# A change to a kernel

A Trainium2 kernel in raw Bass. Each change is traced through the code before it is run; then its result is given, and at the end why.

## The inputs

From the reference program:

~~~python
kernel_name = 'mk_adaln_ffn_d2_seqx_r4_bd82c9'
~~~

The reference program's inputs, by name, type and shape:

~~~text
x: float32 [64, 64, 1024]
cond_128: float32 [64, 128]
fside_S_0: float32 [64]
L0_cond_weight: float32 [64, 16, 9]
L0_cond_c_weight: float32 [64, 128]
L0_ffn_W_base: float32 [1024, 1024]
L0_ffn_b_base: float32 [1024]
L0_ffn_W_router: float32 [8, 1024]
L0_ffn_lora_A: float32 [8, 16, 1024]
L0_ffn_lora_B: float32 [8, 1024, 16]
L1_cond_W0: float32 [128, 128]
L1_cond_b0: float32 [128]
L1_cond_W1: float32 [128, 128]
L1_cond_b1: float32 [128]
L1_cond_W2: float32 [128, 8]
L1_cond_b2: float32 [8]
L1_cond_weight: float32 [8, 64, 64, 1]
L1_cond_bias_k: float32 [8, 64]
L1_ffn_W_base: float32 [1024, 1024]
L1_ffn_b_base: float32 [1024]
L1_ffn_W_gate: float32 [8, 1024]
L1_ffn_W_thr: float32 [1024]
L1_ffn_b_thr: float32 [1]
L1_ffn_A_w: float32 [8, 16, 1024]
L1_ffn_B_w: float32 [8, 1024, 16]
~~~

## The kernel

This version passes the check below.

~~~python
from contextlib import ExitStack
import concourse.bass as bass
from concourse import mybir
F32 = mybir.dt.float32
F16 = mybir.dt.float16
ALU = mybir.AluOpType
ACT = mybir.ActivationFunctionType
AX = mybir.AxisListType
P = 128
NB, CH, L = 64, 64, 1024
D = CH * 2
TILES = NB // 2
KT = L // P
PH = 8
NGRP, CG, TAPS = 4, 16, 9
NNG = 2 * NGRP
BLK = L // PH + 1
BLKP = BLK + 1
EXP, RANK = 8, 16
ER = EXP * RANK
CD, HID, NK = 128, 128, 8
HALF = L // 2
G0W, G1W = ER + EXP, ER + EXP + 1
WROW = 1168
STAGES = 4
S_CONV = 4.0
S_W = 1024.0
S_AGG = 64.0
S_HW = 2.0 / S_W
PSUM0 = 1.0 / (S_CONV * S_W)
PSUM1 = 1.0 / S_W
TINY = 1.1754944e-38
MAX_THR = 0.125
def wait(eng, sem, n):
    if isinstance(n, int) and n <= 0:
        return
    eng.wait_ge(sem, n)
class Step:
    def __init__(self, j, off, known=None):
        self.j, self.off, self.known = j, off, known
    def tile(self, d=0):
        return self.known[self.off + d] if self.known else self.j * 2 + self.off + d
    def pair(self, d=0):
        return self.j + (self.off + d) // 2
    def slot(self, d=0):
        return (self.off + d) % 2
    def there(self, d=0):
        return self.known is not None or 0 <= self.tile(d) < TILES
    def is_tile(self, n, d=0):
        return self.known is None and self.tile(d) == n
def pipeline(eng, body, loop_to, reach):
    for j in (-1, 0, 1):
        for off in (0, 1):
            body(Step(j, off))
    with eng.Fori(2, loop_to) as j:
        known = {n: j * 2 + n for n in range(reach[0], reach[1] + 1)}
        for count in known.values():
            eng.compute_val(count)
        for off in (0, 1):
            body(Step(j, off, known))
    for j in range(loop_to, TILES // 2 + 1):
        for off in (0, 1):
            body(Step(j, off))
def adaln_ffn(nc, x, cond_t, fside, conv_w, w_l0, lora_b0, b_l0, mlp_w, mlp_b2, kern_w, kern_b,
              w_l1, lora_b1, b_l1, b_thr, out):
    with ExitStack() as ctx:
        def sb(name, shape, dt=F32, stack=ctx):
            return stack.enter_context(nc.sbuf_tensor(name, shape, dt))
        def sem(name):
            return ctx.enter_context(nc.semaphore(name))
        w0 = sb("w0", [P, KT, 2, WROW], F16)
        bh = [sb(f"b{i}h", [P, L], F16) for i in range(2)]
        bl = [sb(f"b{i}l", [P, L], F16) for i in range(2)]
        toep_h = sb("toep_h", [P, 2 * PH, CH], F16)
        toep_l = sb("toep_l", [P, 2 * PH, CH], F16)
        ctxb = sb("ctxb", [P, NB * CH])
        aggb = sb("aggb", [P, NB * CH])
        agg_t = sb("agg_t", [P, TILES, CH])
        row16 = sb("row16", [P, 2, CH], F16)
        brow = [sb(f"brow{i}", [P, L]) for i in range(2)]
        ident = sb("ident", [P, P])
        sel = sb("sel", [P, NB], F16)
        tie = sb("tie", [P, EXP, EXP])
        bthr = sb("bthr", [P, 1])
        nthr = sb("nthr", [P, 1])
        x_in = sb("x_in", [P, 2, L])
        xb_all = sb("xb_all", [P, 2 * L])
        xb = xb_all[:, :].rearrange("p (s l) -> p s l", s=2)
        xs = sb("xs", [P, 2, PH, 2, BLKP], F16)
        xp = sb("xp", [P, 2, NNG, 2, BLKP], F16)
        act32 = sb("act32", [P, KT, D])
        yh = sb("yh", [P, KT, D], F16)
        yl = sb("yl", [P, KT, D], F16)
        zh = sb("zh", [P, KT, D], F16)
        zl = sb("zl", [P, KT, D], F16)
        x1 = sb("x1", [P, 2, L])
        x1h = sb("x1h", [P, L], F16)
        x1l = sb("x1l", [P, L], F16)
        aggh = sb("aggh", [P, D], F16)
        aggl = sb("aggl", [P, D], F16)
        stage = sb("stage", [P, STAGES - 1, WROW])
        lg = sb("lg", [P, EXP + 1])
        nmax = sb("nmax", [P, 1])
        ex = sb("ex", [P, EXP])
        dif = sb("dif", [P, EXP, EXP])
        gtm = sb("gtm", [P, EXP, EXP])
        rank = sb("rank", [P, EXP])
        wsel = sb("wsel", [P, EXP])
        wsum = sb("wsum", [P, 2])
        wden = sb("wden", [P, 1])
        winv = sb("winv", [P, 2])
        thr = sb("thr", [P, 1])
        hw = sb("hw", [P, ER])
        hwh = sb("hwh", [P, D], F16)
        hwl = sb("hwl", [P, D], F16)
        with ExitStack() as pre:
            kw = sb("kw", [NK, CH, CH], F32, pre)
            kb = sb("kb", [NK, CH], F32, pre)
            cond = sb("cond", [CD, NB + CH], F32, pre)
            embt, cwt = cond[:, 0:NB], cond[:, NB:NB + CH]
            fsb = sb("fsb", [NB, CH], F32, pre)
            row32 = sb("row32", [NB, 2, CH], F32, pre)
            mlp = sb("mlp", [HID, 2 * HID + NK + 2], F32, pre)
            mw0, mw1, mw2 = mlp[:, 0:HID], mlp[:, HID:2 * HID], mlp[:, 2 * HID:2 * HID + NK]
            mb0, mb1 = (mlp[:, c:c + 1] for c in (2 * HID + NK, 2 * HID + NK + 1))
            mb2 = sb("mb2", [NB, NK], F32, pre)
            h1 = sb("h1", [HID, NB], F32, pre)
            h2 = sb("h2", [HID, NB], F32, pre)
            alg = sb("alg", [NB, NK], F32, pre)
            anm = sb("anm", [NB, 1], F32, pre)
            aex = sb("aex", [NB, NK], F32, pre)
            asum = sb("asum", [NB, 1], F32, pre)
            ainv = sb("ainv", [NB, 1], F32, pre)
            att = sb("att", [NB, NK], F32, pre)
            attt = sb("attt", [NK, NB], F32, pre)
        w1 = sb("w1", [P, KT, 2, WROW], F16)
        toep = x1[:, 0, :].rearrange("p (c o) -> p c o", o=CH)
        acc = [ctx.enter_context(nc.psum_tensor(f"acc{i}", [P, L], F32)) for i in range(2)]
        mix = ctx.enter_context(nc.psum_tensor("mix", [P, L], F32))
        gat = ctx.enter_context(nc.psum_tensor("gat", [P, HALF], F32))
        hwt = ctx.enter_context(nc.psum_tensor("hwt", [P, HALF], F32))
        s_zero = sem("s_zero")
        s_const = sem("s_const")
        s_toep = sem("s_toep")
        s_cond = sem("s_cond")
        s_mlp = sem("s_mlp")
        s_kern = sem("s_kern")
        s_rows = sem("s_rows")
        s_nthr = sem("s_nthr")
        s_toep_h = sem("s_toep_h")
        s_toep_l = sem("s_toep_l")
        s_row_mm = sem("s_row_mm")
        s_row = sem("s_row")
        s_bcast = sem("s_bcast")
        s_bcast_out = sem("s_bcast_out")
        s_mlp_mm = sem("s_mlp_mm")
        s_mlp_act = sem("s_mlp_act")
        s_mlp_dve = sem("s_mlp_dve")
        s_agg = sem("s_agg")
        s_agg_out = sem("s_agg_out")
        s_first = [sem(f"s_first{i}") for i in range(STAGES)]
        s_stage = [sem(f"s_stage{i}") for i in range(STAGES)]
        s_split_h = sem("s_split_h")
        s_split_l = sem("s_split_l")
        s_x = [sem(f"s_xin{i}") for i in range(2)]
        s_xh = sem("s_xh")
        s_xl = sem("s_xl")
        s_xp = [sem(f"s_xp{i}") for i in range(2)]
        s_xb = sem("s_xb")
        s_conv = sem("s_conv")
        s_y32 = sem("s_y32")
        s_yh = sem("s_yh")
        s_yl = sem("s_yl")
        s_g = [sem("s_g0"), sem("s_g1")]
        s_lg = [sem("s_lg0"), sem("s_lg1")]
        s_ex = [sem("s_ex0"), sem("s_ex1")]
        s_dve = sem("s_dve")
        s_hw = [sem("s_hw0"), sem("s_hw1")]
        s_ht = [sem("s_ht0"), sem("s_ht1")]
        s_hth = [sem("s_hth0"), sem("s_hth1")]
        s_htl = [sem("s_htl0"), sem("s_htl1")]
        s_acc = [sem("s_acc0"), sem("s_acc1")]
        s_x1 = sem("s_x1")
        s_x1h = sem("s_x1h")
        s_x1l = sem("s_x1l")
        s_x1b = sem("s_x1b")
        s_aggh = sem("s_aggh")
        s_aggl = sem("s_aggl")
        s_z = sem("s_z")
        s_z32 = sem("s_z32")
        s_zh = sem("s_zh")
        s_zl = sem("s_zl")
        s_o = sem("s_o")
        s_out = [sem(f"s_out{i}") for i in range(2)]
        def weights(src, dst, width):
            return [(src[:, k, :], dst[:, k, 0, 0:width], dst[:, k, 1, 0:width], width) for k in range(KT)]
        lora = [(b, bh[i][:, :], bl[i][:, :], L) for i, b in enumerate((lora_b0, lora_b1))]
        first, second = weights(w_l0, w0, L + G0W), weights(w_l1, w1, L + G1W)
        pieces = first + lora[:1] + second[5:] + lora[1:] + second[:5]
        LAYER0 = KT + 1
        CLEAR = LAYER0 + 4
        slots = [n % STAGES if n < LAYER0 else (n + 1) % (STAGES - 1) for n in range(len(pieces))]
        LAST_IN_XB = max(n for n in range(len(pieces)) if slots[n] == STAGES - 1)
        def staged(n):
            width = pieces[n][3]
            return stage[:, slots[n], 0:width] if slots[n] < STAGES - 1 else xb_all[:, 0:width]
        def landed(eng, n):
            if n < STAGES:
                eng.wait_ge(s_first[n], 16)
            else:
                eng.wait_ge(s_stage[slots[n]], 16 * slots[STAGES:n + 1].count(slots[n]))
        def put_stage(eng, n):
            before = [m for m in range(n) if slots[m] == slots[n]]
            if before:
                eng.wait_ge(s_split_h, before[-1] + 1)
                eng.wait_ge(s_split_l, before[-1] + 1)
            eng.dma_start(staged(n), pieces[n][0]).then_inc((s_stage if before else s_first)[slots[n]], 16)
        def spreads(s):
            return s.is_tile(1) or s.is_tile(2) or s.is_tile(3)
        def by_phase(slot):
            v = x_in[:, slot, :].rearrange("p (b f) -> p f b", f=PH)
            return ((v[:, PH // 2:PH, :], 0, PH // 2, 1), (v[:, 0:PH // 2, :], PH // 2, PH, 0))
        conv_out = mix[:, :].rearrange("p (g c o) -> p g c o", g=NNG, c=PH)
        y_out = act32[:, :, :].rearrange("p c (g o) -> p g c o", g=NNG)
        def row_of(tab, n):
            return tab[:, bass.ds(n * D, D)] if not isinstance(n, int) else tab[:, n * D:(n + 1) * D]
        def agg_of(h, n):
            part = agg_t[h * CH:(h + 1) * CH, bass.ds(n, 1), :] if not isinstance(n, int) else \
                agg_t[h * CH:(h + 1) * CH, n:n + 1, :]
            return part.rearrange("p a o -> p (a o)")
        def rows(ap, n):
            return ap[bass.ds(n * D, D), :] if not isinstance(n, int) else ap[n * D:(n + 1) * D, :]
        block = ctx.enter_context(nc.Block())
        @block.sync
        def _(sp):
            def load_x(slot, n):
                sp.dma_start(x_in[:, slot, :], rows(x, n)).then_inc(s_x[slot], 16)
            sp.dma_start(cond[:, :], cond_t).then_inc(s_cond, 16)
            load_x(0, 0)
            sp.dma_start(x1[:, 0, :], bass.AP(conv_w.tensor, conv_w.offset, [
                [conv_w.shape[1] * CH, CG], [CH, PH], [1, 2 * PH * CH]])).then_inc(s_toep, 16)
            sp.dma_start(fsb[:, :], fside.partition_broadcast(NB)).then_inc(s_cond, 16)
            def body(s):
                if s.there(-2):
                    wait(sp, s_o, s.tile(-1))
                if s.is_tile(-1):
                    for n in (LAYER0, LAYER0 + 1):
                        put_stage(sp, n)
                if s.is_tile(0):
                    for n in (LAYER0 + 3, LAYER0 + 4):
                        put_stage(sp, n)
                if s.known:
                    wait(sp, s_xb, s.tile(2))
                if s.there(2):
                    wait(sp, s_xh, s.tile(3))
                    wait(sp, s_xl, s.tile(3))
                    wait(sp, s_conv, s.tile(1))
                    for g in range(NNG):
                        sp.dma_start(xp[:, s.slot(), g, :, :].rearrange("p h b -> p (h b)"),
                                     xs[g * CG:(g + 1) * CG, s.slot(), :, :, :]
                                     .rearrange("i f h b -> i f (h b)")).then_inc(s_xp[s.slot()], 16)
                if s.is_tile(-2):
                    load_x(1, 1)
                    for n in range(STAGES, LAYER0):
                        put_stage(sp, n)
                if s.is_tile(-1):
                    for n in range(LAYER0 + 2, LAYER0 + 3):
                        put_stage(sp, n)
                if s.is_tile(0):
                    for n in range(LAYER0 + 5, 2 * LAYER0):
                        put_stage(sp, n)
                if s.there(-2):
                    sp.dma_start(rows(out, s.tile(-2)), stage[:, s.slot(), 0:L]).then_inc(s_out[s.slot()], 16)
                if s.there(3) and not s.is_tile(1, 3):
                    if not s.known:
                        wait(sp, s_xb, s.tile(2))
                    load_x(s.slot(3), s.tile(3))
            pipeline(sp, body, TILES // 2 - 2, (-2, 4))
            for p in range(2):
                sp.wait_ge(s_out[p], 16 * TILES // 2)
        @block.gpsimd
        def _(pool):
            for dst, src in ((mlp, mlp_w), (mb2, mlp_b2.partition_broadcast(NB))):
                pool.dma_start(dst[:, :], src).then_inc(s_mlp, 16)
            put_stage(pool, 0)
            nc.gpsimd.memset(sel[:, :], 0.0).then_inc(s_const, 1)
            nc.gpsimd.memset(ident[:, :], 0.0).then_inc(s_const, 1)
            pool.wait_ge(s_const, 2)
            for h in range(2):
                nc.gpsimd.affine_select(out=sel[:, :], in_=sel[:, :], compare_op=ALU.not_equal, fill=1.0,
                                        base=-h * NB, pattern=[[-1, NB]], channel_multiplier=1)\
                    .then_inc(s_const, 1)
                pool.wait_ge(s_const, 3 + h)
            nc.gpsimd.affine_select(out=ident[:, :], in_=ident[:, :], compare_op=ALU.not_equal, fill=1.0,
                                    base=0, pattern=[[-1, P]], channel_multiplier=1).then_inc(s_const, 1)
            for dst, src in ((kb[:, :], kern_b), (kw[:, :, :], kern_w)):
                pool.dma_start(dst, src).then_inc(s_kern, 16)
            for n in range(1, STAGES):
                put_stage(pool, n)
            for dst, src in ((bthr, b_thr), (brow[0], b_l0), (brow[1], b_l1)):
                if dst is brow[0]:
                    pool.wait_ge(s_split_h, 4)
                pool.dma_start(dst[:, :], src.partition_broadcast(P)).then_inc(s_rows, 16)
            nc.gpsimd.memset(tie[:, :, :], 0.0).then_inc(s_const, 1)
            nc.gpsimd.memset(aggh[:, :], 0.0).then_inc(s_const, 1)
            nc.gpsimd.memset(aggl[:, :], 0.0).then_inc(s_const, 1)
            pool.wait_ge(s_const, 6)
            nc.gpsimd.affine_select(out=tie[:, :, :], in_=tie[:, :, :], compare_op=ALU.is_ge, fill=-TINY,
                                    base=0, pattern=[[-1, EXP], [1, EXP]], channel_multiplier=0)\
                .then_inc(s_const, 1)
            def body(s):
                if s.there(0):
                    wait(pool, s_x1, s.tile(1))
                    wait(pool, s_x1h, s.tile(1))
                    wait(pool, s_x1l, s.tile(1))
                    if s.is_tile(0):
                        pool.wait_ge(s_rows, 16 * 3)
                    nc.gpsimd.tensor_tensor(x1[:, s.slot(), :], x1[:, s.slot(), :], brow[1][:, :], ALU.add)\
                        .then_inc(s_x1b, 1)
                if s.there(2):
                    wait(pool, s_x[s.slot()], (s.pair(2) + 1) * 16)
                    wait(pool, s_x1, s.tile(1))
                    if s.is_tile(0, 2):
                        pool.wait_ge(s_rows, 16 * 3)
                        pool.wait_ge(s_split_h, LAST_IN_XB + 1)
                        pool.wait_ge(s_split_l, LAST_IN_XB + 1)
                    nc.gpsimd.tensor_tensor(xb[:, s.slot(), :], x_in[:, s.slot(), :], brow[0][:, :], ALU.add)\
                        .then_inc(s_xb, 1)
            pipeline(pool, body, TILES // 2 - 1, (1, 4))
        @block.scalar
        def _(act):
            def split_high(n):
                if n == CLEAR:
                    act.wait_ge(s_agg, 2)
                landed(act, n)
                nc.scalar.activation(pieces[n][1], staged(n), ACT.Copy, scale=S_W).then_inc(s_split_h, 1)
            def rows_out(n):
                act.wait_ge(s_bcast, n + 1)
                k = n // 2
                nc.scalar.activation((ctxb, aggb)[n % 2][:, k * L:(k + 1) * L], acc[1][:, :], ACT.Copy)\
                    .then_inc(s_bcast_out, 1)
            def agg_out(r):
                act.wait_ge(s_agg, r + 1)
                for q in range(2):
                    for e in range(2):
                        src = acc[1][q * CH:(q + 1) * CH, :].rearrange("p (o b) -> p b o", b=NB)
                        a = nc.scalar.activation(agg_t[e * CH:(e + 1) * CH, :, 32 * r + q:32 * r + 32:2],
                                                 src[:, e:NB:2, :], ACT.Copy)
                a.then_inc(s_agg_out, 1)
            def split_x(s):
                wait(act, s_x[s.slot()], (s.pair(2) + 1) * 16)
                if s.there(0):
                    wait(act, s_xp[s.slot()], (s.pair() + 1) * 16 * NNG)
                for n, (src, f0, f1, b0) in enumerate(by_phase(s.slot())):
                    a = nc.scalar.activation(xs[:, s.slot(), f0:f1, 0, b0:b0 + BLK - 1], src, ACT.Copy)
                a.then_inc(s_xh, 1)
            def prelude():
                act.wait_ge(s_mlp, 16 * 2)
                act.wait_ge(s_mlp_mm, 1)
                nc.scalar.activation(h1[:, :], hwt[:, 0:NB], ACT.Gelu, bias=mb0[:, 0:1]).then_inc(s_mlp_act, 1)
                act.wait_ge(s_toep, 16)
                nc.scalar.activation(toep_h[:, :, :], toep[:, :, :], ACT.Copy, scale=S_CONV).then_inc(s_toep_h, 1)
                act.wait_ge(s_mlp_mm, 2)
                nc.scalar.activation(h2[:, :], gat[:, 0:NB], ACT.Gelu, bias=mb1[:, 0:1]).then_inc(s_mlp_act, 1)
                rows_out(0)
                split_high(0)
                split_high(1)
                act.wait_ge(s_mlp_dve, 2)
                nc.scalar.activation(aex[:, :], alg[:, :], ACT.Exp, bias=anm[:, 0:1], accum_out=asum[:, 0:1])\
                    .then_inc(s_mlp_act, 1)
                for n in range(2, 5):
                    split_high(n)
            def body(s):
                def z_high():
                    wait(act, s_z32, s.tile(0))
                    nc.scalar.activation(zh[:, :, :], act32[:, :, :], ACT.Copy).then_inc(s_zh, 1)
                if s.there(-1) and not s.is_tile(1):
                    z_high()
                if s.there(0):
                    wait(act, s_lg[0], s.tile(1))
                    nc.scalar.activation(ex[:, :], lg[:, 0:EXP], ACT.Exp, bias=nmax[:, 0:1])\
                        .then_inc(s_ex[0], 1)
                if spreads(s):
                    rows_out(2 * s.tile())
                if s.is_tile(1):
                    z_high()
                if s.there(2) and not s.is_tile(1, 2):
                    if s.is_tile(0, 2):
                        act.wait_ge(s_zero, 2)
                    split_x(s)
                if s.is_tile(-2):
                    prelude()
                if s.is_tile(1):
                    for n in range(LAYER0 + 6, LAYER0 + 8):
                        split_high(n)
                if s.there(0):
                    wait(act, s_ht[0], s.tile(1))
                    nc.scalar.activation(hwh[:, :], hwt[:, 0:D], ACT.Copy, scale=S_HW).then_inc(s_hth[0], 1)
                if s.is_tile(1):
                    for n in range(LAYER0 + 8, 2 * LAYER0):
                        split_high(n)
                if s.there(1):
                    wait(act, s_y32, s.tile(2))
                    nc.scalar.activation(yh[:, :, :], act32[:, :, :], ACT.Copy).then_inc(s_yh, 1)
                if spreads(s):
                    rows_out(2 * s.tile() + 1)
                if s.is_tile(-1):
                    split_high(5)
                    split_x(s)
                    split_high(6)
                    rows_out(1)
                    split_high(7)
                    agg_out(0)
                    split_high(8)
                    split_high(9)
                    agg_out(1)
                    split_high(10)
                if s.there(0):
                    if s.is_tile(0):
                        act.wait_ge(s_agg_out, 2)
                        act.wait_ge(s_const, 8)
                    else:
                        wait(act, s_z, s.tile(0))
                    for h in range(2):
                        a = nc.scalar.activation(aggh[h * CH:(h + 1) * CH, h * CH:(h + 1) * CH],
                                                 agg_of(h, s.tile()), ACT.Copy, scale=S_AGG)
                    a.then_inc(s_aggh, 1)
                    wait(act, s_x1, s.tile(1))
                    nc.scalar.activation(x1h[:, :], x1[:, s.slot(), :], ACT.Copy).then_inc(s_x1h, 1)
                if s.is_tile(0):
                    for n in range(LAYER0 + 2, LAYER0 + 6):
                        split_high(n)
                if s.there(-1):
                    wait(act, s_lg[1], s.tile(0))
                    nc.scalar.activation(ex[:, :], lg[:, 0:EXP], ACT.Exp, bias=nmax[:, 0:1],
                                         accum_out=wsum[:, 0:1]).then_inc(s_ex[1], 1)
                    nc.scalar.activation(wsum[:, 1:2], lg[:, EXP:EXP + 1], ACT.Exp, scale=-1.0,
                                         bias=nthr[:, 0:1]).then_inc(s_ex[1], 1)
                    wait(act, s_ht[1], s.tile(0))
                    nc.scalar.activation(hwh[:, :], hwt[:, 0:D], ACT.Copy, scale=S_HW).then_inc(s_hth[1], 1)
            pipeline(act, body, TILES // 2 - 1, (-1, 4))
        @block.vector
        def _(dve):
            def low(dst, full, high, scale, done):
                return nc.vector.scalar_tensor_tensor(out=dst, in0=full, scalar=scale, in1=high,
                                                      op0=ALU.mult, op1=ALU.subtract).then_inc(done, 1)
            def split_low(n):
                dve.wait_ge(s_split_h, n + 1)
                low(pieces[n][2], staged(n), pieces[n][1], S_W, s_split_l)
            def split_rows(n):
                dve.wait_ge(s_row_mm, n + 1)
                src = (gat[0:NB, 128:128 + CH], hwt[0:NB, 128:128 + CH])[n]
                scale = (S_CONV, 1.0)[n]
                if n == 0:
                    dve.wait_ge(s_cond, 16 * 2)
                    nc.vector.tensor_tensor(row32[:, n, :], src, fsb[:, :], ALU.add)\
                        .then_inc(s_row, 1)
                else:
                    nc.vector.tensor_copy(row32[:, n, :], src).then_inc(s_row, 1)
                dve.wait_ge(s_row, 3 * n + 1)
                nc.vector.tensor_scalar(row16[0:NB, n, :], row32[:, n, :], scale, None, ALU.mult)\
                    .then_inc(s_row, 1)
                dve.wait_ge(s_row, 3 * n + 2)
                low(row16[NB:P, n, :], row32[:, n, :], row16[0:NB, n, :], scale, s_row)
            def prelude():
                dve.wait_ge(s_toep_h, 1)
                low(toep_l[:, :, :], toep[:, :, :], toep_h[:, :, :], S_CONV, s_toep_l)
                dve.wait_ge(s_mlp_mm, 3)
                nc.vector.tensor_tensor(alg[:, :], hwt[0:NB, 256:256 + NK], mb2[:, :], ALU.add)\
                    .then_inc(s_mlp_dve, 1)
                dve.wait_ge(s_mlp_dve, 1)
                nc.vector.tensor_reduce(anm[:, :], alg[:, :], AX.X, ALU.max, negate=True).then_inc(s_mlp_dve, 1)
                split_low(0)
                split_low(1)
                dve.wait_ge(s_mlp_act, 3)
                nc.vector.reciprocal(ainv[:, :], asum[:, :]).then_inc(s_mlp_dve, 1)
                dve.wait_ge(s_mlp_dve, 3)
                nc.vector.tensor_scalar(att[:, :], aex[:, :], ainv[:, 0:1], None, ALU.mult).then_inc(s_mlp_dve, 1)
                split_low(2)
                dve.wait_ge(s_mlp_mm, 4)
                nc.vector.tensor_copy(attt[:, :], gat[0:NK, 256:256 + NB]).then_inc(s_mlp_dve, 1)
            def split_x(s):
                wait(dve, s_xh, s.tile(3))
                for src, f0, f1, b0 in by_phase(s.slot()):
                    a = nc.vector.tensor_tensor(xs[:, s.slot(), f0:f1, 1, b0:b0 + BLK - 1], src,
                                                xs[:, s.slot(), f0:f1, 0, b0:b0 + BLK - 1], ALU.subtract)
                a.then_inc(s_xl, 1)
            def y_add(s):
                wait(dve, s_conv, s.tile(2))
                nc.vector.tensor_tensor(
                    y_out, conv_out,
                    row_of(ctxb, s.tile(1)).rearrange("p (g o) -> p g o", g=NNG).unsqueeze(2)
                    .broadcast_to([P, NNG, PH, CG]), ALU.add).then_inc(s_y32, 1)
            DEPTH0, DEPTH1 = 6, 9
            def gate0(s):
                t0 = s.tile() * (DEPTH0 + DEPTH1) - DEPTH1
                if s.is_tile(0):
                    t0 = 0
                wait(dve, s_g[0], s.tile(1))
                nc.vector.tensor_scalar(lg[:, 0:EXP], gat[:, ER:ER + EXP], PSUM0, None, ALU.mult)\
                    .then_inc(s_dve, 1)
                dve.wait_ge(s_dve, t0 + 1)
                nc.vector.tensor_reduce(nmax[:, :], lg[:, 0:EXP], AX.X, ALU.max, negate=True)\
                    .then_inc(s_lg[0], 1)
                wait(dve, s_ex[0], s.tile(1))
                nc.vector.tensor_tensor(dif[:, :, :], ex[:, :].unsqueeze(1).broadcast_to([P, EXP, EXP]),
                                        ex[:, :].unsqueeze(2).broadcast_to([P, EXP, EXP]), ALU.subtract)\
                    .then_inc(s_dve, 1)
                if s.is_tile(0):
                    dve.wait_ge(s_const, 9)
                dve.wait_ge(s_dve, t0 + 2)
                nc.vector.tensor_tensor(gtm[:, :, :], dif[:, :, :], tie[:, :, :], ALU.is_gt).then_inc(s_dve, 1)
                dve.wait_ge(s_dve, t0 + 3)
                nc.vector.tensor_reduce(rank[:, :], gtm[:, :, :], AX.X, ALU.add).then_inc(s_dve, 1)
                dve.wait_ge(s_dve, t0 + 4)
                nc.vector.scalar_tensor_tensor(out=wsel[:, :], in0=rank[:, :], scalar=1.5, in1=ex[:, :],
                                               op0=ALU.is_lt, op1=ALU.mult, accum_out=wden[:, :])\
                    .then_inc(s_dve, 1)
                dve.wait_ge(s_dve, t0 + 5)
                nc.vector.reciprocal(winv[:, 0:1], wden[:, :]).then_inc(s_dve, 1)
                dve.wait_ge(s_dve, t0 + 6)
                weigh(0)
            def weigh(i):
                nc.vector.scalar_tensor_tensor(
                    out=hw[:, :].rearrange("p (e r) -> p e r", e=EXP),
                    in0=gat[:, 0:ER].rearrange("p (e r) -> p e r", e=EXP), scalar=winv[:, 0:1],
                    in1=wsel[:, :].unsqueeze(2).broadcast_to([P, EXP, RANK]),
                    op0=ALU.mult, op1=ALU.mult).then_inc(s_hw[i], 1)
            def gate1(s):
                t0 = s.tile() * (DEPTH0 + DEPTH1) + DEPTH0 - DEPTH1
                if not s.there(0):
                    t0 = TILES * DEPTH0 + s.tile(-1) * DEPTH1
                wait(dve, s_g[1], s.tile(0))
                nc.vector.tensor_scalar(lg[:, :], gat[:, ER:ER + EXP + 1], PSUM1, None, ALU.mult)\
                    .then_inc(s_dve, 1)
                dve.wait_ge(s_dve, t0 + 1)
                nc.vector.tensor_reduce(nmax[:, :], lg[:, 0:EXP], AX.X, ALU.max, negate=True)\
                    .then_inc(s_lg[1], 1)
                wait(dve, s_ex[1], s.tile(0) * 2)
                nc.vector.tensor_scalar(wsum[:, 1:2], wsum[:, 1:2], 1.0, None, ALU.add).then_inc(s_dve, 1)
                dve.wait_ge(s_dve, t0 + 2)
                nc.vector.reciprocal(winv[:, :], wsum[:, :]).then_inc(s_dve, 1)
                dve.wait_ge(s_dve, t0 + 3)
                nc.vector.tensor_scalar(thr[:, :], winv[:, 1:2], MAX_THR, None, ALU.mult).then_inc(s_dve, 1)
                dve.wait_ge(s_dve, t0 + 4)
                nc.vector.tensor_scalar(rank[:, :], ex[:, :], winv[:, 0:1], thr[:, 0:1], ALU.mult,
                                        ALU.subtract).then_inc(s_dve, 1)
                dve.wait_ge(s_dve, t0 + 5)
                nc.vector.tensor_scalar(wsel[:, :], rank[:, :], 0.0, None, ALU.max).then_inc(s_dve, 1)
                dve.wait_ge(s_dve, t0 + 6)
                nc.vector.tensor_reduce(wden[:, :], wsel[:, :], AX.X, ALU.add).then_inc(s_dve, 1)
                dve.wait_ge(s_dve, t0 + 7)
                nc.vector.scalar_tensor_tensor(out=thr[:, :], in0=wden[:, :], scalar=0.0, in1=wden[:, :],
                                               op0=ALU.is_equal, op1=ALU.add).then_inc(s_dve, 1)
                dve.wait_ge(s_dve, t0 + 8)
                nc.vector.reciprocal(winv[:, 0:1], thr[:, :]).then_inc(s_dve, 1)
                dve.wait_ge(s_dve, t0 + 9)
                weigh(1)
            def body(s):
                def z_add():
                    wait(dve, s_z, s.tile(0))
                    if s.there(0):
                        wait(dve, s_yl, s.tile(1))
                    nc.vector.scalar_tensor_tensor(
                        out=act32[:, :, :], in0=mix[:, :].rearrange("p (j n) -> p j n", n=D),
                        scalar=1.0 / S_AGG,
                        in1=row_of(aggb, s.tile(-1)).unsqueeze(1).broadcast_to([P, KT, D]),
                        op0=ALU.mult, op1=ALU.add).then_inc(s_z32, 1)
                if s.there(-1) and not s.is_tile(1):
                    z_add()
                if s.there(-2):
                    wait(dve, s_acc[1], s.tile(-1))
                    wait(dve, s_x1b, s.tile(-1))
                    if s.is_tile(2) or s.is_tile(3):
                        dve.wait_ge(s_split_l, 2 * LAYER0)
                    if s.there(-4):
                        wait(dve, s_out[s.slot()], s.pair(-2) * 16)
                    nc.vector.scalar_tensor_tensor(out=stage[:, s.slot(), 0:L], in0=acc[1][:, :], scalar=PSUM1,
                                                   in1=x1[:, s.slot(), :], op0=ALU.mult, op1=ALU.add)\
                        .then_inc(s_o, 1)
                if s.there(0):
                    gate0(s)
                if s.is_tile(1):
                    z_add()
                if s.there(-1):
                    wait(dve, s_zh, s.tile(0))
                    nc.vector.tensor_tensor(zl[:, :, :], act32[:, :, :], zh[:, :, :], ALU.subtract)\
                        .then_inc(s_zl, 1)
                if s.there(2) and not s.is_tile(1, 2):
                    split_x(s)
                if s.is_tile(-2):
                    prelude()
                if s.is_tile(1):
                    for n in range(LAYER0 + 6, LAYER0 + 8):
                        split_low(n)
                if s.is_tile(0):
                    dve.wait_ge(s_yl, 1)
                    y_add(s)
                if s.there(0):
                    wait(dve, s_hth[0], s.tile(1))
                    low(hwl[:, :], hwt[:, 0:D], hwh[:, :], S_HW, s_htl[0])
                if s.is_tile(1):
                    for n in range(LAYER0 + 8, 2 * LAYER0):
                        split_low(n)
                if s.there(1):
                    if s.is_tile(-1):
                        dve.wait_ge(s_bcast_out, 1)
                    if not s.is_tile(0):
                        wait(dve, s_zl, s.tile(0))
                        y_add(s)
                    if s.is_tile(-1):
                        split_rows(1)
                        split_low(3)
                    wait(dve, s_yh, s.tile(2))
                    nc.vector.tensor_tensor(yl[:, :, :], act32[:, :, :], yh[:, :, :], ALU.subtract)\
                        .then_inc(s_yl, 1)
                if s.is_tile(-1):
                    split_low(4)
                    split_low(5)
                    split_x(s)
                    for n in range(6, LAYER0 + 2):
                        split_low(n)
                        if n == LAYER0 - 1:
                            dve.wait_ge(s_rows, 16 * 3)
                            nc.vector.tensor_scalar(nthr[:, :], bthr[:, :], -1.0, None, ALU.mult)\
                                .then_inc(s_nthr, 1)
                if s.there(0):
                    wait(dve, s_acc[0], s.tile(1))
                    wait(dve, s_xb, s.tile(1))
                    wait(dve, s_o, s.tile(-1))
                    if s.is_tile(0):
                        dve.wait_ge(s_toep_l, 1)
                    nc.vector.scalar_tensor_tensor(out=x1[:, s.slot(), :], in0=acc[0][:, :], scalar=PSUM0,
                                                   in1=xb[:, s.slot(), :], op0=ALU.mult, op1=ALU.add)\
                        .then_inc(s_x1, 1)
                    wait(dve, s_aggh, s.tile(1))
                    for h in range(2):
                        a = nc.vector.scalar_tensor_tensor(
                            out=aggl[h * CH:(h + 1) * CH, h * CH:(h + 1) * CH], in0=agg_of(h, s.tile()),
                            scalar=S_AGG, in1=aggh[h * CH:(h + 1) * CH, h * CH:(h + 1) * CH],
                            op0=ALU.mult, op1=ALU.subtract)
                    a.then_inc(s_aggl, 1)
                    wait(dve, s_x1h, s.tile(1))
                    nc.vector.tensor_tensor(x1l[:, :], x1[:, s.slot(), :], x1h[:, :], ALU.subtract)\
                        .then_inc(s_x1l, 1)
                if s.is_tile(0):
                    for n in range(LAYER0 + 2, LAYER0 + 6):
                        split_low(n)
                if s.there(-1):
                    gate1(s)
                    wait(dve, s_hth[1], s.tile(0))
                    low(hwl[:, :], hwt[:, 0:D], hwh[:, :], S_HW, s_htl[1])
            for b0, b1 in ((0, 1), (BLK - 1, BLKP)):
                nc.vector.memset(xs[:, :, :, :, b0:b1], 0.0).then_inc(s_zero, 1)
            split_rows(0)
            pipeline(dve, body, TILES // 2 - 1, (-1, 4))
        @block.tensor
        def _(pe):
            def gates(i, ah, al, width, k):
                for n, (a, w) in enumerate(((ah, 0), (ah, 1), (al, 0))):
                    m = nc.tensor.matmul(gat[:, 0:width], a[:, k, :], (w0, w1)[i][:, k, w, :][:, L:L + width],
                                         start=(k == 0 and n == 0), stop=(k == KT - 1 and n == 2))
                return m
            def base(i, ah, al, k):
                for n, (a, w) in enumerate(((ah, 0), (ah, 1), (al, 0))):
                    for h in range(2):
                        nc.tensor.matmul(acc[i][:, h * HALF:(h + 1) * HALF], a[:, k, :],
                                         (w0, w1)[i][:, k, w, :][:, h * HALF:(h + 1) * HALF],
                                         start=(k == 0 and n == 0), stop=False)
            def lora_b(i):
                for n, (a, w) in enumerate(((hwh, bh[i]), (hwh, bl[i]), (hwl, bh[i]))):
                    for h in range(2):
                        m = nc.tensor.matmul(acc[i][:, h * HALF:(h + 1) * HALF], a[:, :],
                                             w[:, h * HALF:(h + 1) * HALF], start=False, stop=(n == 2))
                m.then_inc(s_acc[i], 1)
            def turn_hw(i):
                nc.tensor.transpose(hwt[:, 0:D], hw[:, :], ident[:, :]).then_inc(s_ht[i], 1)
            def conv(s):
                for g in range(NNG):
                    c0 = (g % NGRP) * CG
                    for n, (part, band) in enumerate(((0, toep_h), (0, toep_l), (1, toep_h))):
                        for b in range(2):
                            m = nc.tensor.matmul(mix[:, g * P:(g + 1) * P],
                                                 xp[:, s.slot(1), g, part, b:b + P],
                                                 band[:, PH * b:PH * (b + 1), c0:c0 + CG],
                                                 start=(n == 0 and b == 0), stop=(n == 2 and b == 1))
                m.then_inc(s_conv, 1)
            def mixing():
                for j in range(KT):
                    for n, (a, w) in enumerate(((x1h, aggh), (x1h, aggl), (x1l, aggh))):
                        m = nc.tensor.matmul(mix[:, j * D:(j + 1) * D], a[:, j * P:(j + 1) * P], w[:, :],
                                             start=(n == 0), stop=(n == 2))
                m.then_inc(s_z, 1)
            def spread(n):
                if n >= 1:
                    pe.wait_ge(s_bcast_out, n)
                if n == 1:
                    pe.wait_ge(s_row, 6)
                if n == 2:
                    pe.wait_ge(s_agg_out, 2)
                if n in (4, 6):
                    pe.wait_ge(s_o, n // 2 - 1)
                for b in range(16):
                    k = 16 * (n // 2) + b
                    m = nc.tensor.matmul(acc[1][:, b * CH:(b + 1) * CH],
                                         sel[:, k:k + 1].broadcast_to([P, P]), row16[:, n % 2, :],
                                         start=True, stop=True)
                m.then_inc(s_bcast, 1)
            def next_conv(s):
                wait(pe, s_xp[s.slot(1)], (s.pair(1) + 1) * 16 * NNG)
                wait(pe, s_z32, s.tile(0))
                conv(s)
            def mix_channels(s, d=0):
                wait(pe, s_x1h, s.tile(1 + d))
                wait(pe, s_x1l, s.tile(1 + d))
                wait(pe, s_aggl, s.tile(1 + d))
                if s.there(1):
                    wait(pe, s_y32, s.tile(2 + d))
                mixing()
            def prelude():
                pe.wait_ge(s_cond, 16 * 2)
                nc.tensor.matmul(gat[0:NB, 128:128 + CH], embt[:, :], cwt[:, :], start=True, stop=True)\
                    .then_inc(s_row_mm, 1)
                pe.wait_ge(s_mlp, 16 * 2)
                nc.tensor.matmul(hwt[:, 0:NB], mw0[:, :], embt[:, :], start=True, stop=True).then_inc(s_mlp_mm, 1)
                pe.wait_ge(s_row, 3)
                pe.wait_ge(s_const, 5)
                pe.wait_ge(s_mlp_act, 1)
                nc.tensor.matmul(gat[:, 0:NB], mw1[:, :], h1[:, :], start=True, stop=True).then_inc(s_mlp_mm, 1)
                spread(0)
                pe.wait_ge(s_mlp_act, 2)
                nc.tensor.matmul(hwt[0:NB, 256:256 + NK], h2[:, :], mw2[:, :], start=True, stop=True)\
                    .then_inc(s_mlp_mm, 1)
            def attention():
                pe.wait_ge(s_mlp_dve, 4)
                nc.tensor.transpose(gat[0:NK, 256:256 + NB], att[:, :], ident[0:NB, 0:NB]).then_inc(s_mlp_mm, 1)
            def bias_rows():
                pe.wait_ge(s_mlp_dve, 5)
                pe.wait_ge(s_kern, 16 * 2)
                nc.tensor.matmul(hwt[0:NB, 128:128 + CH], attt[:, :], kb[:, :], start=True, stop=True)\
                    .then_inc(s_row_mm, 1)
            def aggregate(r):
                if r == 0:
                    pe.wait_ge(s_bcast_out, 2)
                else:
                    pe.wait_ge(s_agg_out, r)
                for o in range(16):
                    c = 32 * r + 2 * o
                    m = nc.tensor.matmul(acc[1][:, o * NB:(o + 1) * NB],
                                         kw[:, c:c + 2, :].rearrange("k a i -> k (a i)"), attt[:, :],
                                         start=True, stop=True)
                m.then_inc(s_agg, 1)
            def body(s):
                if s.is_tile(-1):
                    prelude()
                    attention()
                if s.there(0):
                    wait(pe, s_yh, s.tile(1))
                    wait(pe, s_yl, s.tile(1))
                    if s.is_tile(0):
                        for k in range(KT):
                            pe.wait_ge(s_split_h, k + 1)
                            pe.wait_ge(s_split_l, k + 1)
                            m = gates(0, yh, yl, G0W, k)
                            if k < 4:
                                base(0, yh, yl, k)
                            if k == 1:
                                spread(1)
                            if k in (2, 3):
                                aggregate(k - 2)
                        m.then_inc(s_g[0], 1)
                        for k in range(4, KT):
                            if k == 6:
                                next_conv(s)
                            base(0, yh, yl, k)
                        pe.wait_ge(s_split_l, LAYER0)
                    else:
                        for k in range(KT):
                            m = gates(0, yh, yl, G0W, k)
                        m.then_inc(s_g[0], 1)
                        if spreads(s):
                            spread(2 * s.tile())
                        if s.is_tile(1):
                            mix_channels(s, -1)
                        for k in range(KT):
                            base(0, yh, yl, k)
                    wait(pe, s_hw[0], s.tile(1))
                    turn_hw(0)
                if s.there(1) and not s.is_tile(0):
                    if s.is_tile(0, 1):
                        pe.wait_ge(s_toep_l, 1)
                    next_conv(s)
                if s.is_tile(-1):
                    bias_rows()
                if spreads(s):
                    spread(2 * s.tile() + 1)
                if s.there(0):
                    wait(pe, s_hth[0], s.tile(1))
                    wait(pe, s_htl[0], s.tile(1))
                    lora_b(0)
                if s.there(-1):
                    wait(pe, s_zh, s.tile(0))
                    wait(pe, s_zl, s.tile(0))
                    if s.is_tile(0, -1):
                        pe.wait_ge(s_split_l, 2 * LAYER0)
                    wait(pe, s_o, s.tile(-1))
                    if spreads(s):
                        pe.wait_ge(s_bcast_out, 2 * s.tile() + 2)
                    for k in range(KT):
                        m = gates(1, zh, zl, G1W, k)
                    m.then_inc(s_g[1], 1)
                    for k in range(KT):
                        base(1, zh, zl, k)
                    wait(pe, s_hw[1], s.tile(0))
                    turn_hw(1)
                if s.there(0) and not s.is_tile(0):
                    mix_channels(s)
                if s.there(-1):
                    wait(pe, s_hth[1], s.tile(0))
                    wait(pe, s_htl[1], s.tile(0))
                    lora_b(1)
            pipeline(pe, body, TILES // 2 - 1, (-1, 3))
def kernel(**inputs):
    import numpy as _np
    import concourse.bacc as _bacc
    from concourse import mybir as _mybir
    from concourse.bass_utils import run_bass_kernel_spmd as _run
    a = {k: _np.asarray(v) for k, v in inputs.items()}
    w0 = _np.concatenate([a["L0_ffn_W_base"], a["L0_ffn_lora_A"].reshape(ER, L), a["L0_ffn_W_router"]])
    w1 = _np.concatenate([a["L1_ffn_W_base"], a["L1_ffn_A_w"].reshape(ER, L), a["L1_ffn_W_gate"],
                          a["L1_ffn_W_thr"].reshape(1, L)])
    args = [
        ("x", a["x"].reshape(NB * CH, L)),
        ("cond_t", _np.concatenate([a["cond_128"].T, a["L0_cond_c_weight"].T], axis=1)),
        ("fside", a["fside_S_0"]),
        ("conv_w", _np.pad(a["L0_cond_weight"].transpose(1, 2, 0), ((0, 0), (PH - 1, PH - 1), (0, 0)))),
        ("w_l0", w0.reshape(L + G0W, P, PH)[:, :, ::-1].transpose(1, 2, 0)),
        ("lora_b0", a["L0_ffn_lora_B"].transpose(0, 2, 1).reshape(ER, L)),
        ("b_l0", a["L0_ffn_b_base"]),
        ("mlp_w", _np.concatenate([a["L1_cond_W0"], a["L1_cond_W1"], a["L1_cond_W2"],
                                   a["L1_cond_b0"][:, None], a["L1_cond_b1"][:, None]], axis=1)),
        ("mlp_b2", a["L1_cond_b2"]),
        ("kern_w", a["L1_cond_weight"].reshape(NK, CH, CH)),
        ("kern_b", a["L1_cond_bias_k"]),
        ("w_l1", w1.reshape(L + G1W, KT, P).transpose(2, 1, 0)),
        ("lora_b1", a["L1_ffn_B_w"].transpose(0, 2, 1).reshape(ER, L)),
        ("b_l1", a["L1_ffn_b_base"]),
        ("b_thr", a["L1_ffn_b_thr"]),
    ]
    nc = _bacc.Bacc("TRN2", target_bir_lowering=False, num_devices=1)
    arrays, aps = {}, {}
    for name, v in args:
        v = _np.ascontiguousarray(v)
        arrays[f"{name}_dram"] = v
        aps[name] = nc.dram_tensor(f"{name}_dram", v.shape, _mybir.dt.from_np(v.dtype), kind="ExternalInput").ap()
    aps["out"] = nc.dram_tensor("out_dram", (NB * CH, L), _mybir.dt.float32, kind="ExternalOutput").ap()
    adaln_ffn(nc, **aps)
    r = _run(nc, [arrays], core_ids=[0])
    return r.results[0]["out_dram"].reshape(NB, CH, L)
~~~

## The check

Each version is built for the chip and then run in the instruction-level simulator with its race detector on. The run must end, and the outputs must be finite and agree with the reference within bounds. A version can fail by a data race, a semaphore race, a deadlock, NaN or inf, wrong values, a read of memory that it has not written, or a refusal by the build. The simulator fills memory that was never written with NaN and refuses most reads of bytes that still belong to an earlier tile.

## Change 1, to the kernel above

~~~diff
--- before.py
+++ after.py
@@ -247,7 +247,7 @@
                     for n in (LAYER0, LAYER0 + 1):
                         put_stage(sp, n)
                 if s.is_tile(0):
-                    for n in (LAYER0 + 3, LAYER0 + 4):
+                    for n in range(LAYER0 + 3, LAYER0 + 6):
                         put_stage(sp, n)
                 if s.known:
                     wait(sp, s_xb, s.tile(2))
@@ -264,17 +264,16 @@
                     for n in range(STAGES, LAYER0):
                         put_stage(sp, n)
                 if s.is_tile(-1):
-                    for n in range(LAYER0 + 2, LAYER0 + 3):
-                        put_stage(sp, n)
-                if s.is_tile(0):
-                    for n in range(LAYER0 + 5, 2 * LAYER0):
-                        put_stage(sp, n)
+                    put_stage(sp, LAYER0 + 2)
                 if s.there(-2):
                     sp.dma_start(rows(out, s.tile(-2)), stage[:, s.slot(), 0:L]).then_inc(s_out[s.slot()], 16)
                 if s.there(3) and not s.is_tile(1, 3):
                     if not s.known:
                         wait(sp, s_xb, s.tile(2))
                     load_x(s.slot(3), s.tile(3))
+                if s.is_tile(0):
+                    for n in range(LAYER0 + 6, 2 * LAYER0):
+                        put_stage(sp, n)
             pipeline(sp, body, TILES // 2 - 2, (-2, 4))
             for p in range(2):
                 sp.wait_ge(s_out[p], 16 * TILES // 2)
@@ -351,7 +350,7 @@
                 wait(act, s_x[s.slot()], (s.pair(2) + 1) * 16)
                 if s.there(0):
                     wait(act, s_xp[s.slot()], (s.pair() + 1) * 16 * NNG)
-                for n, (src, f0, f1, b0) in enumerate(by_phase(s.slot())):
+                for src, f0, f1, b0 in by_phase(s.slot()):
                     a = nc.scalar.activation(xs[:, s.slot(), f0:f1, 0, b0:b0 + BLK - 1], src, ACT.Copy)
                 a.then_inc(s_xh, 1)
             def prelude():
@@ -382,23 +381,21 @@
                         .then_inc(s_ex[0], 1)
                 if spreads(s):
                     rows_out(2 * s.tile())
+                if s.is_tile(0):
+                    split_high(LAYER0 + 2)
                 if s.is_tile(1):
                     z_high()
-                if s.there(2) and not s.is_tile(1, 2):
-                    if s.is_tile(0, 2):
-                        act.wait_ge(s_zero, 2)
+                    for n in range(LAYER0 + 6, LAYER0 + 8):
+                        split_high(n)
+                if s.there(2) and not s.is_tile(0, 2) and not s.is_tile(1, 2):
                     split_x(s)
                 if s.is_tile(-2):
                     prelude()
                 if s.is_tile(1):
-                    for n in range(LAYER0 + 6, LAYER0 + 8):
-                        split_high(n)
+                    split_high(LAYER0 + 8)
                 if s.there(0):
                     wait(act, s_ht[0], s.tile(1))
                     nc.scalar.activation(hwh[:, :], hwt[:, 0:D], ACT.Copy, scale=S_HW).then_inc(s_hth[0], 1)
-                if s.is_tile(1):
-                    for n in range(LAYER0 + 8, 2 * LAYER0):
-                        split_high(n)
                 if s.there(1):
                     wait(act, s_y32, s.tile(2))
                     nc.scalar.activation(yh[:, :, :], act32[:, :, :], ACT.Copy).then_inc(s_yh, 1)
@@ -428,7 +425,7 @@
                     wait(act, s_x1, s.tile(1))
                     nc.scalar.activation(x1h[:, :], x1[:, s.slot(), :], ACT.Copy).then_inc(s_x1h, 1)
                 if s.is_tile(0):
-                    for n in range(LAYER0 + 2, LAYER0 + 6):
+                    for n in range(LAYER0 + 3, LAYER0 + 6):
                         split_high(n)
                 if s.there(-1):
                     wait(act, s_lg[1], s.tile(0))
@@ -580,28 +577,30 @@
                         .then_inc(s_o, 1)
                 if s.there(0):
                     gate0(s)
+                if s.is_tile(0):
+                    split_low(LAYER0 + 2)
                 if s.is_tile(1):
                     z_add()
                 if s.there(-1):
                     wait(dve, s_zh, s.tile(0))
                     nc.vector.tensor_tensor(zl[:, :, :], act32[:, :, :], zh[:, :, :], ALU.subtract)\
                         .then_inc(s_zl, 1)
+                if s.is_tile(1):
+                    for n in range(LAYER0 + 6, LAYER0 + 8):
+                        split_low(n)
                 if s.there(2) and not s.is_tile(1, 2):
                     split_x(s)
                 if s.is_tile(-2):
+                    split_rows(0)
                     prelude()
                 if s.is_tile(1):
-                    for n in range(LAYER0 + 6, LAYER0 + 8):
-                        split_low(n)
+                    split_low(LAYER0 + 8)
                 if s.is_tile(0):
                     dve.wait_ge(s_yl, 1)
                     y_add(s)
                 if s.there(0):
                     wait(dve, s_hth[0], s.tile(1))
                     low(hwl[:, :], hwt[:, 0:D], hwh[:, :], S_HW, s_htl[0])
-                if s.is_tile(1):
-                    for n in range(LAYER0 + 8, 2 * LAYER0):
-                        split_low(n)
                 if s.there(1):
                     if s.is_tile(-1):
                         dve.wait_ge(s_bcast_out, 1)
@@ -610,13 +609,12 @@
                         y_add(s)
                     if s.is_tile(-1):
                         split_rows(1)
-                        split_low(3)
                     wait(dve, s_yh, s.tile(2))
                     nc.vector.tensor_tensor(yl[:, :, :], act32[:, :, :], yh[:, :, :], ALU.subtract)\
                         .then_inc(s_yl, 1)
                 if s.is_tile(-1):
-                    split_low(4)
-                    split_low(5)
+                    for n in range(3, 6):
+                        split_low(n)
                     split_x(s)
                     for n in range(6, LAYER0 + 2):
                         split_low(n)
@@ -644,7 +642,7 @@
                     nc.vector.tensor_tensor(x1l[:, :], x1[:, s.slot(), :], x1h[:, :], ALU.subtract)\
                         .then_inc(s_x1l, 1)
                 if s.is_tile(0):
-                    for n in range(LAYER0 + 2, LAYER0 + 6):
+                    for n in range(LAYER0 + 3, LAYER0 + 6):
                         split_low(n)
                 if s.there(-1):
                     gate1(s)
@@ -652,7 +650,11 @@
                     low(hwl[:, :], hwt[:, 0:D], hwh[:, :], S_HW, s_htl[1])
             for b0, b1 in ((0, 1), (BLK - 1, BLKP)):
                 nc.vector.memset(xs[:, :, :, :, b0:b1], 0.0).then_inc(s_zero, 1)
-            split_rows(0)
+            dve.wait_ge(s_zero, 2)
+            dve.wait_ge(s_x[0], 16)
+            for src, f0, f1, b0 in by_phase(0):
+                a = nc.vector.tensor_copy(xs[:, 0, f0:f1, 0, b0:b0 + BLK - 1], src)
+            a.then_inc(s_xh, 1)
             pipeline(dve, body, TILES // 2 - 1, (-1, 4))
         @block.tensor
         def _(pe):
@@ -780,9 +782,9 @@
                         m.then_inc(s_g[0], 1)
                         if spreads(s):
                             spread(2 * s.tile())
-                        if s.is_tile(1):
-                            mix_channels(s, -1)
                         for k in range(KT):
+                            if s.is_tile(1) and k == 2:
+                                mix_channels(s, -1)
                             base(0, yh, yl, k)
                     wait(pe, s_hw[0], s.tile(1))
                     turn_hw(0)
~~~

### Trace

**1. The hunks, in order.**
- SP, tile 0 top: `range(LAYER0 + 3, LAYER0 + 6)`, so pieces 12, 13, 14; `stage` slots, `s_stage`, `s_split_h/l`.
- SP, later: piece 11 stays in tile -1; pieces 15 to 17 move after `load_x`.
- ACT `split_x`: an unused loop index goes.
- ACT body: `split_high(11)` moves after `ex` of tile 0; 15, 16 move before tile 1's `split_x`, 17 follows it; tile 0's `split_x` and the `s_zero` wait leave ACT.
- ACT tile 0 end: pieces 12 to 14.
- DVE body: the matching `split_low` moves; `split_rows(0)` enters the body of tile -2.
- DVE tile -1: `split_low(3)` comes after `yl`.
- DVE head: waits on `s_zero` and `s_x[0]`, two `tensor_copy` into `xs` slot 0, `s_xh` +1.
- PE tile 1: `mix_channels(s, -1)` moves from before the `base(0, ...)` loop to its k == 2; PSUM `acc[0]`, `mix`.

**2. Staging pieces.** KT = 8 and LAYER0 = 9. Slots for n = 9..17 are 1, 2, 0, 1, 2, 0, 1, 2, 0. Can SP stop for ever at piece 14 ahead of tile 2's xp DMAs? `put_stage(14)` is slot 0 with earlier users 0, 4, 8, 11, so it waits for both split counts to reach 12. ACT reaches `split_high(11)` after `wait(act, s_lg[0], 1)`. That wait needs tile 0's gates, which use xp of tile 0 only. Piece 11 was issued by SP in tile -1 and needs split counts of 9, reached in tile -1. DVE reaches `split_low(11)` after `gate0`, whose `s_ex[0]` comes from ACT before `split_high(11)`. No cycle.

Pieces 15, 16, 17 wait for counts 13, 14, 15. Both engines give those at the end of tile 0, without needing anything of SP after `load_x`. In tile 1 the orders on ACT (z_high, 15, 16, split_x, 17) and DVE (z_add, zl, 15, 16, split_x, 17) match. The output writes to `stage` still wait for `s_split_l` of 18. Closed.

**3. Overlap of w1 with the freed preamble buffers.** Piece 11 is `second[7]`, k = 7, and now splits earlier. The preamble buffers total 16384 + 256 + 512 + 256 + 512 + 1064 + 32 + 256 + 256 + 32 + 4 + 32 + 4 + 4 + 32 + 256 = 19892 bytes. One k of w1 takes 2 * 1168 * 2 = 4672 bytes, so k = 5 starts at 23360, beyond that. Piece 13, k = 0, keeps `act.wait_ge(s_agg, 2)` at n == CLEAR = 13. Closed.

**4. `s_xh` has two producers.** Can ACT's first increment satisfy a wait meant for DVE's? ACT's first `split_x` is now tile 1's, in tile -1, after `wait(act, s_y32, 1)`. That increment comes from DVE's `y_add` after `s_conv` of 1, which needs SP's xp DMAs, which followed `wait(sp, s_xh, 1)`. DVE's own wait for 1 precedes `y_add` in its stream. So both waits for 1 are finished before ACT increments. Counts then go 1, 2, 3 as before. Closed.

**5. Zeros in `xs`.** BLK = 129: the memsets cover columns 0 and 128 to 129; the copies cover 1:129 and 0:128, so they overlap. DVE waits `s_zero` of 2 before its copies. ACT lost its wait, but the `s_y32` of step 4 was raised after DVE passed `dve.wait_ge(s_zero, 2)`. Closed.

**6. Legality and source of the DVE copy.** The source `by_phase(0)` is SBUF fp32 of [128, 4, 128], the destination SBUF fp16 of the same shape, and each operand starts at partition 0. The cast is one VectorE performs. `dve.wait_ge(s_x[0], 16)` covers tile 0's load, which SP issues second. The next load of slot 0 is tile 2's, after SP has waited `s_xh` and `s_xl` of 2 and `s_xb` of 1. DVE's `split_x` waits `s_xh` of 1 before it reads the copies. `split_rows(0)` follows and still waits `s_row_mm` and `s_cond`; PE waits `s_row` of 3, and nothing before it on DVE needs PE. Closed.

**7. PE tile 1: the mixing itself.** Does interleaving disturb accumulation? `base` writes `acc[0]`, two banks; `mixing` writes `mix`, two others. Under the Trainium skill's "PSUM — Partial Sum Buffer", a first matmul clears written-bits over its own bank and quadrants only, so the `acc[0]` groups survive. Sound as to bits.

**8. PE tile 1: the waits that moved with it.** `mix_channels(s, -1)` carries `wait(pe, s_x1h, 1)`, `s_x1l` 1, `s_aggl` 1 and `s_y32` 2. ACT raises `s_x1h` only after `wait(act, s_x1, 1)`, and `s_x1` of 1 is DVE's completion of
`out=x1[:, s.slot(), :], in0=acc[0][:, :]` for tile 0. Before the change, that chain stood ahead of all of tile 1's `base(0, ...)`. Now k = 0 and k = 1 are issued first, and k = 0 has `start=True` on both halves of `acc[0]`. What else orders them after DVE's read?

PE, in order from tile 0's `lora_b(0)` (which raises `s_acc[0]` to 1):
- tile 0 has neither the `there(-1)` block nor `mix_channels`;
- tile 1: `wait(pe, s_yh, 2)`, `wait(pe, s_yl, 2)`;
- 24 gate matmuls into `gat`;
- `spread(2)`: waits `s_bcast_out` 2 and `s_agg_out` 2, both reached in tile -1; the `s_o` wait is for n = 4 and 6 only;
- `base` k = 0, k = 1 into `acc[0]`.

DVE's body for tile 0 raises `s_yl` to 2 at `yl`, and only afterwards reaches `wait(dve, s_acc[0], 1)` and the `acc[0]` read. ACT's `yh` likewise precedes its `x1h`. So neither wait covers the read.

**9. Could another route close it?** `s_hw[0]` of tile 1 is waited after the loop. `s_z32`, `s_hth` and `s_htl` of tile 1 come later too. The gates wait on nothing else. PE program order gives only that PE follows its own `lora_b(0)`. DVE's read also waits for `s_xb` and `s_toep_l`. The read of `acc[0]` for tile 0 and tile 1's k = 0 writes to the same banks and partitions have no ordering edge in this direction. The same page says hardware does not arbitrate such an overlap of TensorE write and VectorE read, and that it raises a collision.

**10. Later tiles.** For tile 2, PE's tile 1 ends with `mix_channels(s)` waiting `s_x1h` of 2 before the next `base`, so steady state stays ordered. The hole is tile 1 alone, and it is traced once in straight-line code.

**11. Weighing.** Staging, the two-producer `s_xh`, the zeros and the new copies close. The moved `mix_channels` took with it the only wait that kept tile 1's first two `base` groups off `acc[0]` until DVE had read tile 0's result. The missing edge exists on every schedule, whatever the timing, so a race detector should report it. Overwritten sums would be a consequence, met no earlier. The forecast is a data race on PSUM `acc[0]` between PE's write and DVE's read.

Verdict before the run: it fails with a data race (chance of passing: 4 in 100).

### Result

The version failed with a data race.

~~~text
PsumBankConflict: PSUM bank conflict (core 0): PE WRITE(acc0) and the earlier DVE READ(acc0) both use PSUM bank 0, partitions 0-31, and nothing orders them: the earlier instruction is DVE instruction #49 and engine PE is only synchronized with DVE instructions through #48.
Prior Instruction I-803 : DVE TensorScalarPtr wait:S[s_toep_l]>=1 out=[dt.float32@x1_set:[[2048, 128], [1, 1024]]] in=[dt.float32@acc0_set:[[1024, 128], [1, 1024]], 0.000244140625, dt.float32@xb_all_set:[[2048, 128], [1, 1024]]] op0=AluOpType.mult reverse0=False op1=AluOpType.add reverse1=False apply_transpose=False is_tensor_scalar_addr=False is_scalar_tensor_tensor=True is_tensor_tensor_scan=False negate_second_output=False  update:S[s_x1]++1
Current Instruction I-1781 :  PE Matmult out=[dt.float32@acc0_set:[[1024, 128], [1, 512]]] in=[dt.float16@w0_set:[[18688, 128], [1, 512]], dt.float16@yh_set:[[1024, 128], [1, 128]]] start_tensor_calc=True stop_tensor_calc=False tile_size=(128, 128) tile_position=(0, 0) 
~~~

## Trying a fix

Steps 8 and 9 of the trace already found this fault: I-1781, the `start=True` `base(0, ...)` write of tile 1 at k == 0, has no edge from I-803, DVE instruction #49, which reads `acc0` and raises `s_x1`. PE is synchronized only through #48, so it needs `s_x1` of 1 before k == 0.

~~~diff
--- before.py
+++ after.py
@@ -783,4 +783,6 @@
                         if spreads(s):
                             spread(2 * s.tile())
+                        if s.is_tile(1):
+                            pe.wait_ge(s_x1, 1)
                         for k in range(KT):
                             if s.is_tile(1) and k == 2:
~~~

The wait puts DVE's completed read of `acc[0]` before both banks are overwritten, while the mixing stays at k == 2. DVE's read needs only `s_acc[0]` of 1 from PE, already raised by tile 0's `lora_b(0)`, so no cycle appears. The second `s_x1` increment follows tile 1's `lora_b(0)`, hence this wait. No space is added. The remaining risk is a fault in the moved splits or the two producers of `s_xh`, whose orders appear closed. Chance of passing: 93 in 100.

The patched version passed the check.

The pass confirms that `pe.wait_ge(s_x1, 1)` orders DVE's read before tile 1's first `base` write; the patched version was not run on a chip. The patch cures the fault. It gives up any overlap of tile 1's k = 0 and 1 with that read, but they may still run before `x1h`, `x1l` and `aggl` are ready, and the mixing stays at k == 2. The other hunks passed only together; none was tested alone.

## Why change 1 failed

The deciding rule is that accesses by two engines to one PSUM bank in the same 32-partition quadrant need an ordering edge; the message reports bank 0, partitions 0-31.

In the earlier passing kernel, tile 1 ran `mix_channels(s, -1)` before the `base` loop. Its `wait(pe, s_x1h, s.tile(1 + d))` asks for 1, which ACT raises only after `wait(act, s_x1, s.tile(1))`, so the read was complete.

A chip is exposed too: the Trainium skill's PSUM page says that a simultaneous TensorE write and VectorE read raise `PSUM_COLLISION`, and that the reader mostly gets wrong data. Whether the timings meet on a chip is not run.

The trace in hindsight. Step 8 decided it, and step 9 excluded other edges. Two side statements are false. Step 11, "the only wait": three of the moved waits covered the read, namely `s_x1h`, `s_x1l` and `s_aggl`, the last two raised by DVE instructions issued after it; the fourth, `s_y32`, did not. Step 10, "PE's tile 1 ends with `mix_channels(s)`": `lora_b(1)` follows it, though the ordering claim holds. The patched version's pass bears out in the simulator, for the change as a whole, the closing of the doubts in steps 2 to 7: staging order, freed buffers, the two producers of `s_xh`, the zeros, the new copies and the interleaved mixing. Their behaviour on a chip is not run.

To carry over. When a call that contains waits is moved into or past a loop on one engine, list what those waits protected for the instructions now ahead of it, here the PSUM accumulator still being read for the previous tile. Check the peeled first tiles separately from the steady state.
